# A change to a kernel

A Trainium2 kernel in raw Bass. Each change is traced through the code before it is run; then its result is given, and at the end why.

## The inputs

The reference program's inputs, by name, type and shape:

~~~text
L0_attn_x: float32 [16, 1024, 256]
L0_attn_ln_gamma: float32 [256]
L0_attn_ln_beta: float32 [256]
L0_attn_Wq: float32 [256, 256]
L0_attn_bq: float32 [256]
L0_attn_Wk: float32 [256, 256]
L0_attn_bk: float32 [256]
L0_attn_Wv: float32 [256, 256]
L0_attn_bv: float32 [256]
L0_attn_Wo: float32 [256, 256]
L0_attn_bo: float32 [256]
L0_ffn_combine_weights: float32 [2048, 8]
L0_ffn_top_idx: int32 [512, 8]
L0_ffn_W1: float32 [8, 256, 1024]
L0_ffn_b1: float32 [8, 1024]
L0_ffn_W2: float32 [8, 1024, 256]
L0_ffn_b2: float32 [8, 256]
L0_c: float32 [16, 256]
L0_wmod: float32 [256, 1536]
~~~

## The kernel

This version passes the check below. Parts that the changes do not touch are left out, as marked.

~~~python
from contextlib import ExitStack
import concourse.bass as bass
import numpy as np
from concourse import mybir
F32 = mybir.dt.float32
BF16 = mybir.dt.bfloat16
I32 = mybir.dt.int32
U32 = mybir.dt.uint32
ALU = mybir.AluOpType
ACT = mybir.ActivationFunctionType
AX = mybir.AxisListType
P = 128
HEADS = 16
NG = 4
HG = HEADS // NG
DMA = 16
# ... lines 17 to 25 left out
def reuse(eng, sem, value):
    if not isinstance(value, int) or value > 0:
        eng.wait_ge(sem, value)
# ... lines 29 to 33 left out
def build(nc, a, out):
    x = a["L0_attn_x"]
    B, L, D = x.shape
    DH = D // HEADS
    T = L // P
# ... lines 39 to 41 left out
    SEL = a["L0_ffn_combine_weights"].shape[0]
    C = a["L0_ffn_top_idx"].shape[0]
    FF = a["L0_ffn_W1"].shape[2]
    SB = SEL // L
    assert (DH, KC, ROWS) == (16, 2, 96) and L == 1024 and B % 2 == 0 and SEL == SB * L
# ... lines 47 to 56 left out
    sum_d = nc.dram_tensor("sum_rows", [SEL + P, D], F32, kind="Internal").ap()
    with ExitStack() as outer:
        keep = lambda n, s, d: outer.enter_context(nc.sbuf_tensor(n, s, d))
        ident = keep("ident", [P, P], F32)
        mask = keep("mask", [P, 512], F32)
        wo = keep("wo", [P, KC, D], F32)
        ones3 = keep("ones3", [3, P], BF16)
# ... lines 64 to 66 left out
        stored = [outer.enter_context(nc.semaphore(f"p3_stored{n}")) for n in range(2)]
        with ExitStack() as middle:
            unit0 = FirstUnit(nc, middle, L)
            with ExitStack() as front:
# ... lines 71 to 76 left out
                phase0(nc, a, ps, first, unit0, rsx, nmx, ident, mask, cos_t, sin_t, w_all, wo, bcol, ones3, mods_d, out_bias_d, b2_d,
                       tok_d)
                phase1(nc, x, ps, first, ident, cos_t, sin_t, w_all, bcol, rsx, nmx, unit0, mask, mods_d, q_d, k_d, v_d)
            late = OutputRows(nc, middle, B, L, D)
            phase2(nc, a, B, L, ps, ident, mask, unit0, late, mods_d, out_bias_d, rec_d, q_d, k_d, v_d, max_d, att_d)
            with ExitStack() as back:
                ffn = Chosen(nc, back, a, SB, D)
                phase3(nc, a, ffn, late, stored, ps, ident, wo, ones3, rsx, nmx, mods_d, out_bias_d, b2_d, att_d, rec_d, tok_d, sum_d, out)
                phase4(nc, a, ffn, ps, ident, mask, ones3, tok_d, sum_d, out)
class FirstRows:
    def __init__(self, nc, stack, B, T, D, ring):
        sb = lambda n, s, d: stack.enter_context(nc.sbuf_tensor(n, s, d))
        sem = lambda n: stack.enter_context(nc.semaphore(n))
# ... lines 90 to 99 left out
        self.x_in = tuple(sem(f"p1_x_in{r}") for r in range(ring))
# ... lines 101 to 103 left out
def phase0(nc, a, ps, f, unit0, rsx, nmx, ident, mask, cos_t, sin_t, w_all, wo, bcol, ones3, mods_d, out_bias_d, b2_d, tok_d):
    B, _, D = mods_d.shape
# ... lines 106 to 108 left out
    L = cos_t.shape[1]
    T = L // P
    HALF_DH = DH // 2
    scale = DH ** -0.5
    with ExitStack() as ctx:
        sb = lambda n, s, d: ctx.enter_context(nc.sbuf_tensor(n, s, d))
        sem = lambda n: ctx.enter_context(nc.semaphore(n))
# ... lines 116 to 134 left out
        ob = sb("ob", [B, D], F32)
# ... lines 136 to 154 left out
        stored = sem("p0_stored")
# ... lines 156 to 175 left out
        def _(sp):
            x = a["L0_attn_x"]
            def load_x(b):
                sp.dma_start(f.xin[:, b], x[b].rearrange("(t p) d -> p t d", p=P)).then_inc(f.x_in[b], DMA)
            sp.dma_start(c[:, :], a["L0_c"]).then_inc(c_in, DMA)
            sp.dma_start(ident[:, :], a["const_ident"]).then_inc(c_in, DMA)
# ... lines 182 to 187 left out
            for dst, src in loads:
                sp.dma_start(dst, src).then_inc(loaded, DMA)
# ... lines 190 to 194 left out
            sp.dma_start(mods_d, rows[:, :, :]).then_inc(stored, DMA)
            sp.wait_ge(rows_done, 2)
            sp.dma_start(out_bias_d, ob3[:, :, :]).then_inc(stored, DMA)
            sp.wait_ge(rows_done, 3)
            sp.dma_start(b2_d.rearrange("k (e d) -> e k d", e=E), b2p[:, :, :]).then_inc(stored, DMA)
            sp.wait_ge(stored, 3 * DMA)
            sp.wait_ge(comb, DMA)
        @block.scalar
        def _(act):
            act.wait_ge(c_in, 2 * DMA)
            nc.scalar.activation(e[:, :], c[:, :], ACT.Exp, scale=-1.0).then_inc(exp_done, 1)
            with nc.allow_non_contiguous_dma("one column per contraction chunk or rotation half"):
                for dst, src in small:
                    act.dma_start(dst, src).then_inc(small_in, DMA)
# ... lines 209 to 220 left out
        def _(pool):
# ... lines 222 to 229 left out
            pool.tensor_tensor(sums, f.stx[:, :, 1], f.stx[:, :, 4], ALU.add)
            pool.tensor_tensor(gap, f.stx[:, :, 1], f.stx[:, :, 4], ALU.subtract)
            link(pool.tensor_tensor(spread, f.stx[:, :, 2], f.stx[:, :, 5], ALU.add))
            link(pool.tensor_scalar(half_sum, gap, D / 4.0, None, ALU.mult))
            link(pool.tensor_tensor(gap, gap, half_sum, ALU.mult))
            link(pool.tensor_scalar(half_sum, sums, -0.5, None, ALU.mult))
            pool.tensor_tensor(spread, spread, gap, ALU.add).then_inc(f.agx_done, 1)
            pool.wait_ge(f.rsx_done, 1)
            pool.tensor_tensor(nmx[:, 0, :], half_sum, rsx[:, 0, :], ALU.mult).then_inc(f.statx, 1)
# ... lines 239 to 241 left out
        def _(pe):
            pe.wait_ge(c_in, 2 * DMA)
            pe.wait_ge(silu_done, 1)
            for k in range(KC):
                last = pe.transpose(ps[:, 0, k * B:(k + 1) * B], silu[:, k * P:(k + 1) * P], ident[0:B, 0:B])
# ... lines 247 to 272 left out
            for n in range(2):
                for half in range(2):
                    reuse(pe, tab_copied, 2 * n + half - 1)
                    for t in range(4):
                        last = pe.transpose(ps[:, 6 + half, t * P:(t + 1) * P], rope_x[:, n, 4 * half + t, :], ident[:, :])
                    last.then_inc(tab_done, 1)
        @block.vector
        def _(dve):
# ... lines 281 to 285 left out
            dve.memset(ones3[:, :], 1.0)
            dve.memset(f.eps[:, :], EPS)
            dve.wait_ge(exp_done, 1)
            link(dve.tensor_scalar(e[:, :], e[:, :], 1.0, None, ALU.add))
            link(dve.reciprocal(e[:, :], e[:, :]))
            dve.tensor_tensor(silu[:, :], c[:, :], e[:, :], ALU.mult).then_inc(silu_done, 1)
# ... lines 292 to 294 left out
            dve.wait_ge(f.x_in[0], DMA)
# ... lines 296 to 317 left out
            for k in range(KC):
                dve.tensor_scalar(w_all[:, k, 0:D], w_raw_p[:, k, 0:2, :].rearrange("p c n -> p (c n)"),
                                  gamma[:, k:k + 1], scale, ALU.mult, ALU.mult)
                dve.tensor_scalar(w_all[:, k, D:2 * D], w_raw_p[:, k, 2:4, :].rearrange("p c n -> p (c n)"),
                                  gamma[:, k:k + 1], None, ALU.mult)
                dve.tensor_scalar(w_all[:, k, 2 * D:3 * D], w_raw[:, k, 2 * D:3 * D], gamma[:, k:k + 1], None, ALU.mult)
# ... lines 324 to 327 left out
            link(dve.tensor_scalar(sign[:, :, :], gates, 0.0, 2.0, ALU.is_ge, ALU.mult))
            link(dve.scalar_tensor_tensor(size[:, :, :], gates, -1.0, gates, ALU.mult, ALU.max))
            link(dve.tensor_scalar(size[:, :, :], size[:, :, :], 0.25, None, ALU.max))
            link(dve.scalar_tensor_tensor(rows[:, M_GA:M_GB + 1:M_GB - M_GA, :], sign[:, :, :], -1.0, size[:, :, :],
                                          ALU.add, ALU.mult))
            link(dve.tensor_copy(rows[:, M_SA, :], mod[:, 0, :]))
            link(dve.tensor_copy(rows[:, M_SB, :], mod[:, 3, :]))
            link(dve.tensor_scalar(rows[:, M_CA1, :], mod[:, 1, :], 1.0, None, ALU.add))
            link(dve.tensor_scalar(rows[:, M_CB1, :], mod[:, 4, :], 1.0, None, ALU.add))
            dve.tensor_tensor(rows[:, M_A2, :], rows[:, M_GA, :], rows[:, M_CA1, :], ALU.mult).then_inc(rows_done, 1)
            dve.wait_ge(loaded, LOADED)
            dve.wait_ge(bias_done, 1)
            link(dve.tensor_tensor(bvcol[:, :], ps[:, 5, 0:256:128], bvcol[:, :], ALU.add))
            dve.tensor_copy(bvx[:, :, :], bvcol[:, :].rearrange("p (k o) -> p k o", o=1).to_broadcast([P, KC, B])) \
               .then_inc(bv_spread, 1)
            link(dve.tensor_tensor(ob[:, :], mod[:, 0, :], bo[:, :], ALU.add))
            dve.wait_ge(bv_done, 1)
            link(dve.tensor_tensor(ob[:, :], ps[0:B, 0, 256:512], ob[:, :], ALU.add))
            link(dve.tensor_tensor(ob[:, :], ob[:, :], rows[:, M_GA, :], ALU.mult))
            split3(dve, link, ob[:, :], ob3[:, 0, :], ob_rest[:, :], ob3[:, 1, :], ob3[:, 2, :]).then_inc(rows_done, 1)
            link(dve.tensor_tensor(bcol[:, :], ps[:, 4, 0:512:128], braw[:, :], ALU.add))
            link(dve.tensor_scalar(bcol[:, 0:2], bcol[:, 0:2], scale, None, ALU.mult))
            split3(dve, link, b2row[:, :], b2p[:, 0, :], b2_rest[:, :], b2p[:, 1, :], b2p[:, 2, :]) \
                .then_inc(rows_done, 1)
def phase1(nc, x, ps, f, ident, cos_t, sin_t, w_all, bcol, rsx, nmx, unit0, mask, mods_d, q_d, k_d, v_d):
    B, L, D = x.shape
    T = L // P
# ... lines 355 to 362 left out
    with ExitStack() as ctx:
        sb = lambda n, s, d: ctx.enter_context(nc.sbuf_tensor(n, s, d))
        sem = lambda n: ctx.enter_context(nc.semaphore(n))
# ... lines 366 to 377 left out
        x_in, ones_set = f.x_in, f.ones_set
# ... lines 379 to 430 left out
        def _(sp):
            def load(b):
# ... lines 433 to 437 left out
                if b >= RING:
                    sp.dma_start(xin[:, r], x[b].rearrange("(t p) d -> p t d", p=P)).then_inc(x_in[r], DMA)
                sp.dma_start(mods[:, r], mods_d[b, 0:2, :].partition_broadcast(P)) \
                  .then_inc(mod_in[r], DMA)
            def store(b):
                p = b % 2
                if b == B - 1:
                    save_half(sp, 0, 0, (0, 1))
                    save_half(sp, 1, 0, (0, 1))
                sp.wait_ge(v_copied, b * T + T)
                for g in range(NG):
                    sp.dma_start(v_d[b, g], v_st[:, p, g].rearrange("p t n -> p (t n)")).then_inc(v_stored[p], DMA)
                if b == B - 1:
                    save_half(sp, 0, 1, (0, 1))
                    save_half(sp, 1, 1, (0,))
                else:
                    for which in range(2):
                        save_rows(sp, b, which)
            for b in range(RING + 2):
                load(b)
            for b in range(B):
# ... lines 459 to 464 left out
                store(b)
# ... lines 466 to 471 left out
        def _(dve):
            def take_x(b, k):
                r = b % RING
                if k == 0:
                    dve.wait_ge(x_in[r], (b // RING + 1) * DMA)
                    reuse(dve, agx_done, b)
# ... lines 478 to 483 left out
            def take_h(b, t):
                if t == 0:
                    reuse(dve, agh_done, b)
                if b == 0:
                    dve.wait_ge(h_mul, t + 1)
                    dve.tensor_tensor(h[:, 0, t, :], h[:, 0, t, :], mods[:, 0, M_SA, :], ALU.add).then_inc(first_done, 1)
# ... lines 490 to 493 left out
            def invert_h(b):
                dve.wait_ge(sdh_done, b + 1)
                reuse(dve, xn_done, (b - 1) * T)
                dve.reciprocal(rsh[:, b % 2, :], sd[:, 1, :]).then_inc(rsh_done, 1)
            def multiply(n):
                blk, which = n % NP // 2, n % 2
                dve.wait_ge(qk_done, n + 1)
                reuse(dve, rope_done, n)
                at = slice(blk * W, (blk + 1) * W)
                for e in range(2):
                    c = 2 * which + e
                    dve.scalar_tensor_tensor(m1[:, e, :], half(n, e), bcol[:, c:c + 1], cos_t[:, at], ALU.add, ALU.mult)
                for e in range(2):
                    c = 2 * which + e
                    ins = dve.scalar_tensor_tensor(half(n, e), half(n, e), bcol[:, c:c + 1], sin_t[:, at], ALU.add, ALU.mult)
                ins.then_inc(rope_mul, 1)
            def combine(n):
                dve.wait_ge(rope_mul, n + 1)
                dve.tensor_tensor(half(n, 1), m1[:, 0, :], half(n, 1), ALU.subtract)
                dve.tensor_tensor(half(n, 0), m1[:, 1, :], half(n, 0), ALU.add).then_inc(rope_done, 1)
            def take_rest(n):
                dve.wait_ge(hi_done, n + 1)
                reuse(dve, lo_done, n - 1)
# ... lines 517 to 538 left out
            dve.tensor_copy(unit0.unit_b[:, :], ident[:, :]).then_inc(unit0.consts, 1)
# ... lines 540 to 543 left out
        def _(act):
            def root(b, which, ready, done):
                reuse(act, rsh_done if which else rsx_done, b)
# ... lines 547 to 559 left out
            def copy_x(b, t, last):
                act.wait_ge(xt_done, b * T + last + 1)
                blk, at = t // 4, t % 4
                if at == 0:
                    reuse(act, v_done, (b - 1) * T + 4 * blk + 4)
                nc.scalar.copy(x_t[:, blk, :, at * P:(at + 1) * P],
                               ps[:, PS_X, t % 2 * D:t % 2 * D + D].rearrange("p (k n) -> p k n", k=KC)).then_inc(xt_copied, 1)
            def copy_v(b, t):
                p = b % 2
                act.wait_ge(v_done, b * T + t // 2 * 2 + 2)
                if t == 0:
                    reuse(act, v_stored[p], b // 2 * (DMA * NG))
                dst = v_st[:, p, :, t, :].rearrange("p g (h n) -> p g h n", h=HG)[:, :, :, 0:D // HEADS]
                nc.scalar.copy(dst, ps[:, PS_V, t % 2 * D:t % 2 * D + D].rearrange("p (g h n) -> p g h n", g=NG, h=HG)) \
                  .then_inc(v_copied, 1)
            def high(n):
                act.wait_ge(rope_done, n + 1)
                b = n // NP
                if n % NP == 0:
                    reuse(act, stage_stored[b % 2], b // 2 * (DMA * STORES))
# ... lines 580 to 613 left out
        def _(pool):
            def modulate(b, t):
# ... lines 616 to 618 left out
                reuse(pool, xt_done, (b - 2) * T + t + 1)
                pool.wait_ge(h1_done, b * T + t + 1)
                pool.tensor_tensor(h[:, p, t, :], xin[:, r, t, :], mods[:, r, M_CA1, :], ALU.mult).then_inc(h_mul, 1)
                if b > 0:
                    pool.wait_ge(h_mul, b * T + t + 1)
                    pool.tensor_tensor(h[:, p, t, :], h[:, p, t, :], mods[:, r, M_SA, :], ALU.add).then_inc(h_done, 1)
# ... lines 625 to 629 left out
            def join(b, which, st, ready, count, rooted, done):
                pool.wait_ge(ready, count)
                reuse(pool, rooted, b)
                pool.tensor_tensor(sums[:, which, :], st[:, :, 1], st[:, :, 4], ALU.add)
                pool.tensor_tensor(gap[:, which, :], st[:, :, 1], st[:, :, 4], ALU.subtract)
                link(pool.tensor_tensor(spread[:, which, :], st[:, :, 2], st[:, :, 5], ALU.add))
                link(pool.tensor_scalar(half_sum[:, which, :], gap[:, which, :], D / 4.0, None, ALU.mult))
                link(pool.tensor_tensor(gap[:, which, :], gap[:, which, :], half_sum[:, which, :], ALU.mult))
                link(pool.tensor_scalar(half_sum[:, which, :], sums[:, which, :], -0.5, None, ALU.mult))
                pool.tensor_tensor(spread[:, which, :], spread[:, which, :], gap[:, which, :], ALU.add).then_inc(done, 1)
            def centre(which, nm, rs):
                return pool.tensor_tensor(nm, half_sum[:, which, :], rs, ALU.mult)
# ... lines 642 to 644 left out
            def slot(s):
# ... lines 646 to 656 left out
                if b is not None and k == 0:
                    pool.wait_ge(rsh_done, b + 1)
                    reuse(pool, xn_done, (b - 1) * T)
# ... lines 660 to 669 left out
        def _(pe):
            def turn_x(b, t, first):
                pe.wait_ge(xn_done, b * T + t + 1)
                reuse(pe, xt_copied, b * T + first)
                for k in range(KC):
                    ins = pe.transpose(ps[:, PS_X, t % 2 * D + k * P:t % 2 * D + (k + 1) * P], h[:, b % 2, t, k * P:(k + 1) * P], ident[:, :])
                ins.then_inc(xt_done, 1)
            def project(n):
                b, blk, which = n // NP, n % NP // 2, n % 2
                pe.wait_ge(xt_copied, b * T + 4 * blk + 4)
                reuse(pe, rest_done, n - QR + 1)
# ... lines 681 to 686 left out
            def values(b, t):
                reuse(pe, v_copied, b * T + t // 2 * 2)
# ... lines 689 to 704 left out
class FirstUnit:
    def __init__(self, nc, stack, L):
        T = L // P
# ... lines 708 to 712 left out
        self.ones_set = stack.enter_context(nc.semaphore("p2_ones_set"))
# ... lines 714 to 716 left out
def load_unit(sp, b, g, q, k, v, q_d, k_d, v_d, qk_in, v_in):
    row = lambda d, part, n: d[b, g, part:part + n].rearrange("s (d h) t -> (s d) h t", h=HG)
    for dst, src in (
# ... lines 720 to 722 left out
    ):
        sp.dma_start(dst, src).then_inc(qk_in, DMA)
    sp.dma_start(v[:, :, :, :].rearrange("p t h n -> p (t h n)"), v_d[b, g]).then_inc(v_in, DMA)
INV_STEPS = 5
class OutputRows:
    def __init__(self, nc, stack, B, L, D):
        sb = lambda n, s, d: stack.enter_context(nc.sbuf_tensor(n, s, d))
        sem = lambda n: stack.enter_context(nc.semaphore(n))
        T, KC = L // P, D // P
        self.XR, self.RR = 3, 4
# ... lines 733 to 740 left out
        self.xb = sb("x_b", [P, self.XR, T, D], F32)
        self.a2 = sb("a2_b", [P, self.XR, D], F32)
        self.gate = sb("gate_b", [P, 2, D], F32)
        self.ob = sb("ob_b", [3, 4, D], BF16)
        self.num_in = (sem("p3_num_in0"), sem("p3_num_in1"))
        self.small_in = (sem("p3_small_in0"), sem("p3_small_in1"))
        self.x_in = tuple(sem(f"p3_x_in{r}") for r in range(self.XR))
# ... lines 748 to 750 left out
def load_sums(sp, o, att_d, b):
    reuse(sp, o.inv_step, INV_STEPS * b)
# ... lines 753 to 757 left out
def invert_sums(dve, o, b):
    done = lambda n: INV_STEPS * b + n
    dve.wait_ge(o.den_in, (b + 1) * DMA)
    reuse(dve, o.inv_stored, b * DMA)
# ... lines 762 to 778 left out
def load_residual(sp, o, x, mods_d, b):
    r = b % o.XR
    sp.dma_start(o.xb[:, r], x[b].rearrange("(t p) d -> p t d", p=P)).then_inc(o.x_in[r], DMA)
    sp.dma_start(o.a2[:, r], mods_d[b, M_A2, :].partition_broadcast(P)).then_inc(o.x_in[r], DMA)
def load_gate(sp, o, mods_d, out_bias_d, b):
    sp.dma_start(o.gate[:, b % 2], mods_d[b, M_GA, :].partition_broadcast(P)).then_inc(o.small_in[b % 2], DMA)
    sp.dma_start(o.ob[:, b % 4], out_bias_d[b]).then_inc(o.small_in[b % 2], DMA)
def phase2(nc, a, B, L, ps, ident, mask, unit0, o, mods_d, out_bias_d, rec_d, q_d, k_d, v_d, max_d, att_d):
    T = L // P
# ... lines 788 to 800 left out
    cut = lambda pieces: sum(len(p[1]) for p in pieces if diag(p))
# ... lines 802 to 830 left out
    with ExitStack() as ctx:
        sb = lambda n, s, d: ctx.enter_context(nc.sbuf_tensor(n, s, d))
        sem = lambda n: ctx.enter_context(nc.semaphore(n))
# ... lines 834 to 874 left out
        def _(sp):
# ... lines 876 to 885 left out
            def store(un, c):
                b, g, u = un
                wait_apart(sp, o_copied, u * 2 + c + 1)
                sp.dma_start(att_d[b, g, :, c * HALF:(c + 1) * HALF], o_sb[:, c, :]).then_inc(o_stored[c], DMA)
# ... lines 890 to 893 left out
            def step(un, ahead):
                b, g, u = un
                final = isinstance(b, int) and b == LAST
                if not (isinstance(b, int) and b == 0 and g == 0):
# ... lines 898 to 901 left out
                    store(was, 1)
                if not (final and g == NG - 1):
                    maxima(unit(b, g + 1))
                store(un, 0)
# ... lines 906 to 926 left out
            def epilogue():
                store(unit(LAST, NG - 1), 1)
# ... lines 929 to 962 left out
        def _(dve):
# ... lines 964 to 968 left out
            def negate(un):
# ... lines 970 to 972 left out
                reuse(dve, m_saved, u * DMA - DMA)
                dve.tensor_scalar(hi, src, -1.0, None, ALU.mult).then_inc(m_hi, 1)
                dve.wait_ge(m_hi, u + 1)
                dve.scalar_tensor_tensor(m_rest[:, g % 2, :], src, -1.0, hi, ALU.mult, ALU.subtract).then_inc(m_left, 1)
            def largest(un, s):
# ... lines 978 to 982 left out
                if per == 4:
                    src = ps[:, at:at + 2, :].rearrange("p b (r n) -> p b r n", r=4)
                    dst = m[:, :, 0:8:4].rearrange("p h t -> p t h")
                elif per == 2:
                    src = ps[:, at:at + 2, :].rearrange("p b (r n) -> p (b r) n", r=2)
                    dst = m[:, :, i]
                else:
                    src = ps[:, at:at + 2, 0:w]
                    dst = mx0[:, g % 2, h:h + 2, i - 4] if i >= 4 and k0 == 0 else m[:, h:h + 2, i]
                dve.tensor_reduce(dst, src, AX.X, ALU.max).then_inc(a_free, 1)
# ... lines 993 to 1019 left out
        def _(act):
            def copy_out(un, c):
                b, g, u = un
                act.wait_ge(pv_done, u * NPC + (FIRST_HALF if c == 0 else NPC))
                reuse(act, o_stored[c], u * DMA)
                nc.scalar.copy(o_sb[:, c, :], ps[:, PS_O, :]).then_inc(o_copied, 1)
            def exp(un, i):
                b, g, u = un
                w = width(PIECES[i])
                for h in range(HG):
                    n = i * HG + h
                    act.wait_ge(b_ready, u * NEXP + n + 1)
                    if h == 0:
                        reuse(act, pv_done, u * NPC + i - RING + 1)
# ... lines 1034 to 1046 left out
        def _(pe):
            def fill(un, n, first=False):
# ... lines 1049 to 1058 left out
                if half == 0 and s - 2 == TURN:
                    reuse(pe, m_left, u)
                elif half == 0:
                    reuse(pe, a_free, u * NR + (real(s - 2) + 1 if s >= 2 else s - 1))
# ... lines 1063 to 1074 left out
            def turn_max(un):
                b, g, u = un
                pe.wait_ge(max_done, u + 1)
                pe.transpose(ps[0:HG * T, PS_A + 2 * (TURN % 2), 0:P], mx[:, g % 2].rearrange("p h t -> p (h t)"),
                             ident[:, :]).then_inc(turned, 1)
            def scores_for_exp(un, i, h):
# ... lines 1081 to 1084 left out
                reuse(pe, exp_done, earlier(u, g, n, NEXP))
# ... lines 1086 to 1089 left out
            def weigh(un, i):
                b, g, u = un
                c, blocks = PIECES[i]
                if i == 0:
                    pe.wait_ge(v_in[g], b * DMA + DMA)
                    reuse(pe, o_copied, u * 2)
# ... lines 1096 to 1119 left out
                            fill(ahead, n)
                        if ahead is None and un[1] == NG - AHEAD and n == 4:
                            pe.wait_ge(a_free, B * NG * NR)
                            turn_max(unit(LAST, NG - 1))
                    if i >= LAG:
                        weigh(un, i - LAG)
                    elif not first:
                        weigh(prior(un), NPC + i - LAG)
            prologue()
            for u in range(B * NG):
                step(unit(0, u), unit(0, u + AHEAD) if u + AHEAD < B * NG else None, first=(u == 0))
            for i in range(NPC - LAG, NPC):
                weigh(unit(LAST, NG - 1), i)
class Chosen:
    def __init__(self, nc, stack, a, SB, D):
        sb = lambda n, s, d: stack.enter_context(nc.sbuf_tensor(n, s, d))
        sem = lambda n: stack.enter_context(nc.semaphore(n))
        SEL, E = a["L0_ffn_combine_weights"].shape
        C, FF = a["L0_ffn_top_idx"].shape[0], a["L0_ffn_W1"].shape[2]
        KC, FT = D // P, FF // P
        self.SB, self.E, self.CT, self.NT = SB, E, C // P, SEL // P
        self.x2 = sb("x2_all", [P, self.NT, D], F32)
        self.mods = sb("mods_4", [P, SB, 3, D], F32)
        self.idx = sb("idx", [P, self.CT, E], I32)
        self.spare = sb("spare", [P, 1], F32)
        self.zero = sb("zero_rows", [P, D], F32)
        self.b1r = sb("b1r", [E * FT, P], F32)
        self.b2 = sb("b2", [3, E * D], BF16)
        self.w1 = sb("w1", [P, 2, KC, FF], F32)
        self.w2 = sb("w2", [P, 2, FT, D], F32)
        self.gx = sb("gx", [P, 2, self.CT, D + E], F32)
        self.loaded = sem("ffn_loaded")
        self.w_in = (sem("ffn_w_in0"), sem("ffn_w_in1"))
        self.g_in = (sem("ffn_g_in0"), sem("ffn_g_in1"))
        self.spare_in = sem("ffn_spare_in")
        self.h_stored = sem("ffn_h_stored")
        self.LOADED = DMA * (4 + SB)
def gather(pool, f, tok_d, e):
    for c in range(f.CT):
        pool.indirect_dma_start(
            f.gx[:, e % 2, c, :], None, tok_d,
            bass.IndirectOffsetOnAxis(ap=f.idx[:, c, e:e + 1].bitcast(U32), axis=0)).then_inc(f.g_in[e % 2], DMA)
def load_expert(sp, a, f, e, part):
    if part == 0:
        sp.dma_start(f.w1[:, e % 2], a["L0_ffn_W1"][e].rearrange("(k p) f -> p k f", p=P)).then_inc(f.w_in[e % 2], DMA)
    else:
        sp.dma_start(f.w2[:, e % 2], a["L0_ffn_W2"][e].rearrange("(f p) d -> p f d", p=P)).then_inc(f.w_in[e % 2], DMA)
def phase3(nc, a, ffn, o, stored, ps, ident, wo, ones3, rsx, nmx, mods_d, out_bias_d, b2_d, att_d, rec_d, tok_d, sum_d, out):
    x = a["L0_attn_x"]
    B, L, D = x.shape
    NT = ffn.NT
    SEL = NT * P
    T = L // P
    KC = D // P
    DH = D // HEADS
    HALF = L // 2
    SB = (sum_d.shape[0] - P) // L
    PS_R, PS_C = 0, 2
    XR, CR, RR = o.XR, 4, o.RR
    FIRST_H = NT + 6
    LAST_H = SB + (FIRST_H + 2 * NT + 2) // T + 1
    NQ = 2 * KC
    SPREAD_AT, NORM_AT = (0, 1, 3, 4), (1, 2, 4, 5)
    with ExitStack() as ctx:
        sb = lambda n, s, d: ctx.enter_context(nc.sbuf_tensor(n, s, d))
        sem = lambda n: ctx.enter_context(nc.semaphore(n))
        pair = lambda n: (sem(n + "0"), sem(n + "1"))
        num, rec, rows, xb, a2, gate, ob = o.num, o.rec, o.rows, o.xb, o.a2, o.gate, o.ob
        num_in, small_in, x_in, rec_in = o.num_in, o.small_in, o.x_in, o.rec_in
        st = sb("st4", [P, NT, 6], F32)
        ag = sb("ag4", [P, NT, 2], F32)
        sd = sb("sd4", [P, NT], F32)
        rs = sb("rs4", [P, NT], F32)
        nm = sb("nm4", [P, NT], F32)
        eps = sb("eps4", [P, 1], F32)
        st_done, ag_done, sd_done, nm_done = sem("p3_st"), sem("p3_ag"), sem("p3_sd"), sem("p3_nm")
        eps_set, zero_set = sem("p3_eps"), sem("p3_zero")
        xn_done, h_mul, h_done = sem("p3_xn"), sem("p3_h_mul"), sem("p3_h")
        n_t = sb("n_t", [P, 2, KC, L], F32)
        res = sb("res_b", [P, 2, T, D], F32)
# ... lines 1200 to 1206 stand in the diff
        def _(sp):
            def load_rec(b):
                reuse(sp, spread, (b - RR + 1) * NQ)
                load_inverse(sp, o, rec_d, b)
            def load_num(b):
# ... lines 1212 to 1228 stand in the diff
                      .then_inc(ffn.loaded, DMA)
                with nc.allow_non_contiguous_dma("a few indices per row"):
                    sp.dma_start(ffn.idx[:, :, :], a["L0_ffn_top_idx"].rearrange("(c p) e -> p c e", p=P)) \
                      .then_inc(ffn.loaded, DMA)
                    sp.dma_start(ffn.spare[:, :], a["const_iota"][0:P].rearrange("(p o) -> p o", o=1)) \
                      .then_inc(ffn.loaded, DMA)
                sp.dma_start(ffn.b1r[:, :], a["L0_ffn_b1"].rearrange("e (f p) -> (e f) p", p=P)).then_inc(ffn.loaded, DMA)
                sp.dma_start(ffn.b2[:, :], b2_d).then_inc(ffn.loaded, DMA)
                sp.wait_ge(zero_set, 1)
                sp.dma_start(sum_d[SEL:SEL + P], ffn.zero[:, :]).then_inc(ffn.spare_in, DMA)
            load_sums(sp, o, att_d, B - 1)
            for b in range(B):
                if b + 2 < B:
                    load_small(b + 2)
                    load_num(b + 2)
                if b + XR - 1 < B and b >= 1:
                    load_x(b + XR - 1)
                if b == 1:
                    save_inverse(sp, o, rec_d, B - 1)
                if b + 3 < B:
                    load_rec(b + 3)
                if b == 1:
                    load_chosen()
                if 5 <= b < 9:
                    load_expert(sp, a, ffn, (b - 5) // 2, (b - 5) % 2)
# ... lines 1254 to 1260 stand in the diff
                sp.wait_ge(ffn.g_in[p], DMA * ffn.CT)
            sp.wait_ge(ffn.loaded, ffn.LOADED)
            sp.wait_ge(ffn.spare_in, DMA)
        @block.vector
        def _(dve):
            def scale_weights(b):
                p = b % 2
                dve.wait_ge(small_in[p], (b // 2 + 1) * 2 * DMA)
                reuse(dve, c_done, (b - 1) * T)
                for k in range(KC):
                    ins = dve.tensor_tensor(wg[:, p, k, :], wo[:, k, :], gate[:, p, :], ALU.mult)
                ins.then_inc(wg_done, 1)
            def normalise(b, q):
                k, half = q % KC, q // KC
                at = slice(half * HALF, (half + 1) * HALF)
                if q == 0:
                    dve.wait_ge(num_in[b % 2], (b // 2 + 1) * KC * DMA)
                    reuse(dve, c_done, (b - 1) * T)
                dve.wait_ge(spread, b * NQ + q + 1)
                dve.tensor_tensor(n_t[:, b % 2, k, at], num[:, b % 2, k, at], ps[:, PS_R + q % 2, :], ALU.mult) \
                   .then_inc(norm_done, 1)
            def finish(b, t):
                n = b * T + t
                if t == 0:
                    reuse(dve, stored[b % 2], b // 2 * DMA)
                dve.wait_ge(c_done, n + 1)
                dve.wait_ge(r_done, n + 1)
                dst = ffn.x2[:, n, :] if b < SB else x2[:, b % 2, t, :]
                dve.tensor_tensor(dst, ps[:, PS_C + n % CR, 0:D], res[:, b % 2, t, :], ALU.add).then_inc(x2_done, 1)
            def prepare(e):
                if e == 0:
                    dve.memset(eps[:, :], EPS).then_inc(eps_set, 1)
                if 0 <= e < NT:
                    dve.wait_ge(x2_done, e + 1)
                    dve.bn_stats(st[:, e, :], ffn.x2[:, e, :]).then_inc(st_done, 1)
                if 1 <= e <= NT:
                    dve.wait_ge(st_done, e)
                    dve.bn_aggr(ag[:, e - 1, :], st[:, e - 1, :]).then_inc(ag_done, 1)
                if e == NT + 4:
                    dve.wait_ge(sd_done, 1)
                    dve.reciprocal(rs[:, :], sd[:, :]).then_inc(nm_done, 1)
                    dve.wait_ge(nm_done, 1)
                    dve.wait_ge(ag_done, NT)
                    dve.scalar_tensor_tensor(nm[:, :], ag[:, :, 0], -1.0, rs[:, :], ALU.mult, ALU.mult).then_inc(nm_done, 1)
                n, late = divmod(e - FIRST_H, 2)
                if late == 1 and 0 <= n - 1 < NT:
                    dve.wait_ge(h_mul, n)
                    dve.tensor_tensor(ffn.x2[:, n - 1, :], ffn.x2[:, n - 1, :], ffn.mods[:, (n - 1) // T, 0, :], ALU.add) \
                       .then_inc(h_done, 1)
            scale_weights(0)
            for q in range(NQ):
                normalise(0, q)
            for b in range(B):
                if b + 1 < B:
                    scale_weights(b + 1)
                for t in range(T):
                    if t == 1 and b == 0:
                        invert_sums(dve, o, B - 1)
                    finish(b, t)
                    prepare((b - SB) * T + t)
                    if t in NORM_AT and b + 1 < B:
                        normalise(b + 1, NORM_AT.index(t))
        @block.scalar
        def _(act):
            def first_norm(b, t):
                p = b % 2
                if t == 0:
                    act.wait_ge(x_in[b % XR], (b // XR + 1) * 2 * DMA)
# ... lines 1329 to 1334 stand in the diff
                    act.wait_ge(ag_done, NT)
                    nc.scalar.activation(sd[:, :], ag[:, :, 1], ACT.Sqrt, bias=eps[:, :]).then_inc(sd_done, 1)
                n, late = divmod(e - FIRST_H, 2)
                if late == 0 and 0 <= n < NT:
                    if n == 0:
                        act.wait_ge(nm_done, 2)
                    if n % T == 0:
                        act.wait_ge(stored[n // T], DMA)
                    nc.scalar.activation(ffn.x2[:, n, :], ffn.x2[:, n, :], ACT.Identity, bias=nm[:, n:n + 1],
                                         scale=rs[:, n:n + 1]).then_inc(xn_done, 1)
            for b in range(B):
# ... lines 1346 to 1351 stand in the diff
                p = b % 2
# ... lines 1353 to 1361 stand in the diff
                    if n == 0:
                        pool.wait_ge(ffn.loaded, ffn.LOADED)
                    pool.wait_ge(xn_done, n + 1)
                    pool.tensor_tensor(ffn.x2[:, n, :], ffn.x2[:, n, :], ffn.mods[:, n // T, 1, :], ALU.mult) \
                        .then_inc(h_mul, 1)
            pool.memset(ffn.zero[:, :], 0.0).then_inc(zero_set, 1)
            for b in range(B):
                for t in range(T):
                    residual(b, t)
                    scale((b - SB) * T + t)
                if b in (LAST_H + 2, LAST_H + 3):
                    if b == LAST_H + 2:
                        pool.wait_ge(ffn.h_stored, DMA)
                    gather(pool, ffn, tok_d, b - LAST_H - 2)
        @block.tensor
        def _(pe):
            def spread_rec(b, q):
                k, half = q % KC, q // KC
                n = b * NQ + q
                if q == 0:
                    pe.wait_ge(rec_in[b % RR], (b // RR + 1) * DMA)
                reuse(pe, norm_done, n - 1)
                mine = rows[:, k * (HEADS // KC):(k + 1) * (HEADS // KC), :].rearrange("p h n -> p (h n)")
                pe.matmul(ps[:, PS_R + q % 2, :], mine, rec[:, b % RR, half * HALF:(half + 1) * HALF],
                          start=True, stop=True).then_inc(spread, 1)
            def product(b, t):
# ... lines 1388 to 1397 stand in the diff
                ins.then_inc(c_done, 1)
            pe.wait_ge(o.rows_done, 1)
            for q in range(NQ):
                spread_rec(0, q)
            for b in range(B):
                for t in range(T):
                    product(b, t)
                    if t in SPREAD_AT and b + 1 < B:
                        spread_rec(b + 1, SPREAD_AT.index(t))
def phase4(nc, a, ffn, ps, ident, mask, ones3, tok_d, sum_d, out):
    SEL, W = tok_d.shape
    D = sum_d.shape[1]
    SB = ffn.SB
    E = W - D
    C = a["L0_ffn_top_idx"].shape[0]
    FF = a["L0_ffn_W1"].shape[2]
    KC, CT, FT, NT = D // P, C // P, FF // P, SEL // P
    PER_B = NT // SB
    PS_X, PS_H, PS_Y, PS_S, PS_I = 0, 2, 4, 6, 7
    YR = 8
    assert SB == 2
    mods, idx, spare, b1r, b2, w1, w2, gx = ffn.mods, ffn.idx, ffn.spare, ffn.b1r, ffn.b2, ffn.w1, ffn.w2, ffn.gx
    loaded, w_in, g_in = ffn.loaded, ffn.w_in, ffn.g_in
    with ExitStack() as ctx:
        sb = lambda n, s, d: ctx.enter_context(nc.sbuf_tensor(n, s, d))
        sem = lambda n: ctx.enter_context(nc.semaphore(n))
        pair = lambda n: (sem(n + "0"), sem(n + "1"))
        idxf = sb("idxf", [P, E * CT], F32)
        b1 = sb("b1", [P, E * FT], F32)
        gx_t = sb("gx_t", [P, KC, C], F32)
        hid = sb("hid", [P, FT, C], F32)
        second = sb("second", [P, E * CT], F32)
        first = sb("first", [P, E * CT], F32)
        later = sb("later", [P, P], F32)
        same = sb("same", [P, 2, CT, P], F32)
        twice = sb("twice", [P, CT, P], F32)
        again = sb("again", [P, E * CT], F32)
        away = sb("away", [P, E * CT], F32)
        dest = sb("dest", [P, E * CT], I32)
        gate1 = sb("gate1", [P, 2, D], F32)
        gate = sb("gate4", [P, 2, D], F32)
        y = sb("y", [P, 2, D], F32)
        ys = sb("ys", [P, YR, D], F32)
        chain = sem("p4_chain")
        b1_done, b1_copied = sem("p4_b1"), sem("p4_b1_copied")
        idx_ready = sem("p4_idx_ready")
        gt_done, gt_copied = sem("p4_gt"), sem("p4_gt_copied")
        hid_done, act_done = sem("p4_hid"), sem("p4_act")
        y_done, y_scaled = sem("p4_y"), sem("p4_y_scaled")
        id_done, same_done, twice_done = sem("p4_id"), sem("p4_same"), sem("p4_twice")
        dest_chain, dest_done = sem("p4_dest_chain"), sem("p4_dest")
        gate_mul, gate_done = sem("p4_gate_mul"), sem("p4_gate")
        s_done, s_copied, added = sem("p4_s"), sem("p4_s_copied"), sem("p4_added")
        moved = sem("p4_moved")
        block = ctx.enter_context(nc.Block())
        @block.sync
        def _(sp):
            for e in range(2, E):
                sp.wait_ge(y_done, (e - 1) * CT)
                for part in range(2):
                    load_expert(sp, a, ffn, e, part)
            sp.wait_ge(added, DMA * E * CT)
            sp.dma_start(out[0:SB].rearrange("b (n p) d -> (b n) (p d)", p=NT),
                         sum_d[0:SEL].rearrange("(n p) d -> n (p d)", p=NT)).then_inc(moved, DMA)
            sp.wait_ge(moved, DMA)
        @block.gpsimd
        def _(pool):
            def add(e, c):
                n = e * CT + c
                if c == 0:
                    pool.wait_ge(dest_done, e + 1)
                pool.wait_ge(s_copied, n + 1)
                if n:
                    pool.wait_ge(added, DMA * n)
                pool.indirect_dma_start(
                    sum_d, bass.IndirectOffsetOnAxis(ap=dest[:, n:n + 1].bitcast(U32), axis=0),
                    ys[:, n % YR, :], None, compute_op=ALU.add).then_inc(added, DMA)
            for e in range(E):
                for c in range(CT):
                    if c == CT - 1 and e + 2 < E:
                        pool.wait_ge(y_scaled, (e + 1) * CT)
                        gather(pool, ffn, tok_d, e + 2)
                    add(e, c)
        @block.vector
        def _(dve):
            dve.wait_ge(loaded, ffn.LOADED)
# ... lines 1484 to 1489 left out
            dve.tensor_scalar(second[:, :], idxf[:, :], float(SEL // SB), None, ALU.is_ge).then_inc(chain, 1)
            dve.tensor_scalar(first[:, :], idxf[:, :], float(SEL // SB), None, ALU.is_lt).then_inc(chain, 1)
            dve.tensor_scalar(away[:, :], idxf[:, :], -1.0, spare[:, :], ALU.mult, ALU.add).then_inc(chain, 1)
            dve.wait_ge(chain, 4)
            dve.tensor_scalar(away[:, :], away[:, :], float(SEL), None, ALU.add).then_inc(chain, 1)
            def repeats(e):
# ... lines 1496 to 1503 left out
                dve.tensor_tensor(twice[:, :, :], same[:, e % 2],
                                  later[:, :].rearrange("p (o n) -> p o n", o=1).to_broadcast([P, CT, P]),
                                  ALU.mult).then_inc(twice_done, 1)
# ... lines 1507 to 1511 left out
                dve.tensor_tensor(again[:, own], again[:, own], away[:, own], ALU.mult).then_inc(dest_chain, 1)
                dve.wait_ge(dest_chain, 3 * e + 2)
                dve.tensor_tensor(again[:, own], again[:, own], idxf[:, own], ALU.add).then_inc(dest_chain, 1)
                dve.wait_ge(dest_chain, 3 * e + 3)
                dve.tensor_copy(dest[:, own], again[:, own]).then_inc(dest_done, 1)
            def gate_rows(n):
                if n >= 2:
                    dve.wait_ge(y_scaled, n - 1)
                dve.tensor_scalar(gate1[:, n % 2, :], mods[:, 1, 2, :], second[:, n:n + 1], None, ALU.mult) \
                   .then_inc(gate_mul, 1)
                dve.wait_ge(gate_mul, n + 1)
                dve.scalar_tensor_tensor(gate[:, n % 2, :], mods[:, 0, 2, :], first[:, n:n + 1], gate1[:, n % 2, :],
                                         ALU.mult, ALU.add).then_inc(gate_done, 1)
            for e in range(E):
# ... lines 1526 to 1532 left out
                for c in range(CT):
# ... lines 1534 to 1539 left out
                    dve.scalar_tensor_tensor(y[:, n % 2, :], ps[:, PS_Y + c % 2, 0:D], gx[:, e % 2, c, D + e:D + e + 1],
                                             gate[:, n % 2, :], ALU.mult, ALU.mult).then_inc(y_scaled, 1)
# ... lines 1542 to 1563 left out
        def _(pe):
            pe.wait_ge(loaded, ffn.LOADED)
            pe.transpose(ps[:, PS_S, 0:E * FT], b1r[:, :], ident[0:E * FT, 0:E * FT]).then_inc(b1_done, 1)
            def turn(e):
                pe.wait_ge(g_in[e % 2], DMA * CT * (e // 2 + 1))
                for c in range(CT):
# ... lines 1570 to 1572 left out
                    for k in range(KC):
                        ins = pe.transpose(ps[:, PS_X + c % 2, k * P:(k + 1) * P], gx[:, e % 2, c, k * P:(k + 1) * P],
                                           ident[:, :])
                    ins.then_inc(gt_done, 1)
            def spread(e):
# ... lines 1578 to 1581 left out
                for c in range(CT):
                    n = e * CT + c
                    ins = pe.transpose(ps[:, PS_I, c * P:(c + 1) * P], idxf[:, n:n + 1].to_broadcast([P, P]), ident[:, :])
# ... lines 1585 to 1593 left out
            for e in range(E):
# ... lines 1595 to 1610 left out
                for c in range(CT):
# ... lines 1612 to 1615 left out
                    pe.matmul(o, ones3[:, :], b2[:, e * D:(e + 1) * D], start=True, stop=False)
# ... lines 1617 to 1639 left out
def kernel(**inputs):
# ... lines 1641 to 1648 left out
    B, L, D = arrays['L0_attn_x'].shape
# ... lines 1650 to 1656 left out
~~~

## The check

Each version is built for the chip and then run in the instruction-level simulator with its race detector on. The run must end, and the outputs must be finite and agree with the reference within bounds. A version can fail by a data race, a semaphore race, a deadlock, NaN or inf, wrong values, a read of memory that it has not written, or a refusal by the build. The simulator fills memory that was never written with NaN and refuses most reads of bytes that still belong to an earlier tile.

## Change 1, to the kernel above

~~~diff
--- before.py
+++ after.py
@@ -1200,7 +1200,7 @@
         wg = sb("wg", [P, 2, KC, D], F32)
         x2 = sb("x2", [P, 2, T, D], F32)
         spread, norm_done, wg_done = sem("p3_spread"), sem("p3_norm"), sem("p3_wg")
-        r_norm, r_mul, r_done = sem("p3_r_norm"), sem("p3_r_mul"), sem("p3_r")
+        r_norm, r_done = sem("p3_r_norm"), sem("p3_r")
         c_done, x2_done = sem("p3_c"), sem("p3_x2")
         block = ctx.enter_context(nc.Block())
         @block.sync
@@ -1212,17 +1212,13 @@
                 reuse(sp, norm_done, (b - 1) * NQ)
                 load_numerators(sp, o, att_d, b)
             def load_x(b):
+                reuse(sp, c_done, (b - XR) * T + T)
                 reuse(sp, r_done, (b - XR) * T + T)
                 load_residual(sp, o, x, mods_d, b)
             def load_small(b):
                 reuse(sp, wg_done, b - 1)
                 reuse(sp, c_done, (b - 3) * T)
                 load_gate(sp, o, mods_d, out_bias_d, b)
-            def store(b):
-                sp.wait_ge(x2_done, b * T + T)
-                dst = sum_d[b * L:(b + 1) * L] if b < SB else out[b]
-                rows2 = ffn.x2[:, b * T:(b + 1) * T, :] if b < SB else x2[:, b % 2]
-                sp.dma_start(dst.rearrange("(t p) d -> p t d", p=P), rows2).then_inc(stored[b % 2], DMA)
             def load_chosen():
                 for b in range(SB):
                     sp.dma_start(ffn.mods[:, b], mods_d[b, M_SB:M_GB + 1, :].partition_broadcast(P)) \
@@ -1254,7 +1250,6 @@
                 if b == LAST_H:
                     sp.wait_ge(h_done, NT)
                     sp.dma_start(tok_d[:, 0:D].rearrange("(n p) d -> p n d", p=P), ffn.x2[:, :, :]).then_inc(ffn.h_stored, DMA)
-                store(b)
             for p in range(2):
                 sp.wait_ge(stored[p], DMA * (B // 2))
                 sp.wait_ge(ffn.w_in[p], 2 * DMA)
@@ -1329,6 +1324,11 @@
                 reuse(act, x2_done, (b - 2) * T + t + 1)
                 nc.scalar.activation(res[:, p, t, :], xb[:, b % XR, t, :], ACT.Identity, bias=nmx[:, b, t:t + 1],
                                      scale=rsx[:, b, t:t + 1]).then_inc(r_norm, 1)
+            def store(b):
+                act.wait_ge(x2_done, b * T + T)
+                dst = sum_d[b * L:(b + 1) * L] if b < SB else out[b]
+                rows2 = ffn.x2[:, b * T:(b + 1) * T, :] if b < SB else x2[:, b % 2]
+                act.dma_start(dst.rearrange("(t p) d -> p t d", p=P), rows2).then_inc(stored[b % 2], DMA)
             def choose(e):
                 if e == NT + 2:
                     act.wait_ge(eps_set, 1)
@@ -1346,6 +1346,10 @@
                 for t in range(T):
                     first_norm(b, t)
                     choose((b - SB) * T + t)
+                if b >= 2:
+                    store(b - 2)
+            store(B - 2)
+            store(B - 1)
         @block.gpsimd
         def _(pool):
             def residual(b, t):
@@ -1353,9 +1357,7 @@
                 pool.wait_ge(r_norm, b * T + t + 1)
                 if t == 0:
                     pool.wait_ge(x_in[b % XR], (b // XR + 1) * 2 * DMA)
-                pool.tensor_tensor(res[:, p, t, :], res[:, p, t, :], a2[:, b % XR, :], ALU.mult).then_inc(r_mul, 1)
-                pool.wait_ge(r_mul, b * T + t + 1)
-                pool.tensor_tensor(res[:, p, t, :], res[:, p, t, :], xb[:, b % XR, t, :], ALU.add).then_inc(r_done, 1)
+                pool.tensor_tensor(res[:, p, t, :], res[:, p, t, :], a2[:, b % XR, :], ALU.mult).then_inc(r_done, 1)
             def scale(e):
                 n, late = divmod(e - FIRST_H, 2)
                 if late == 1 and 0 <= n < NT:
@@ -1388,10 +1390,12 @@
                 n = b * T + t
                 if t == 0:
                     pe.wait_ge(wg_done, b + 1)
+                    pe.wait_ge(x_in[b % XR], (b // XR + 1) * 2 * DMA)
                     pe.wait_ge(norm_done, b * NQ + NQ)
                 reuse(pe, x2_done, n - CR + 1)
                 c = ps[:, PS_C + n % CR, 0:D]
-                pe.matmul(c, ones3[:, :], ob[:, b % 4, :], start=True, stop=False)
+                pe.matmul(c, ident[:, :], xb[:, b % XR, t, :], start=True, stop=False)
+                pe.matmul(c, ones3[:, :], ob[:, b % 4, :], start=False, stop=False)
                 for k in range(KC):
                     ins = pe.matmul(c, n_t[:, b % 2, k, t * P:(t + 1) * P], wg[:, b % 2, k, :], start=False,
                                     stop=(k == KC - 1))
~~~

### Trace

1. The diff, in its order.
   - Semaphore `r_mul` goes; `r_norm` and `r_done` stay.
   - `load_x` on SP gains a reuse wait on `c_done` before refilling `xb`/`a2` slot `b % XR`.
   - `store` leaves SP, taking its wait `x2_done >= b * T + T` and its increments of `stored[b % 2]`.
   - SP's batch loop no longer calls `store(b)`.
   - ACT gains `store(b)`, with the same wait, source, destination and semaphore.
   - ACT's loop calls `store(b - 2)` after all T passes of batch b, for b >= 2; two tail stores follow.
   - Pool's `residual` keeps the multiply by `a2` and drops the add of `xb`.
   - PE's `product` waits on `x_in` and adds a matmul `ident` by `xb` that opens the group in bank `PS_C + n % CR`; the `ones3` matmul becomes `start=False`.

2. Constants. L is 1024, so T = 8. Phase 4 asserts `SB == 2`. `SEL == SB * L` gives 2048, so NT = 16. `FIRST_H = NT + 6` = 22. `LAST_H` = 2 + (22 + 32 + 2) // 8 + 1 = 2 + 7 + 1 = 10. The gathers stand at batches 12 and 13, so the kernel is meant for B of at least 14, and the loops pass well beyond batch 4.

3. `r_mul` removed. Its increment and its wait both stood in the `residual` lines that the diff removes. `finish` waits `r_done >= n + 1`, now raised by the multiply itself. The in-place multiply waits `r_norm >= b * T + t + 1`, raised by ACT's write of the same `res` tile. That handover is ordered.

4. Refilling `xb`. Is any reader unguarded? The readers are ACT's first normalisation and the new PE matmul. For `load_x(3)`, issued at SP trip b = 1, the waits are `c_done >= (3 - 3) * 8 + 8` = 8 and `r_done >= 8`. The eighth `c_done` is the last matmul of `product(0, 7)`, and matmuls complete in program order, so the `xb` matmuls of batch 0 are over. `r_done` 8 implies `r_norm` 8, hence ACT's reads, and it also covers Pool's reads of `a2`. Both kinds of reader are covered.

5. Who fills `xb` for the new matmul? `load_residual` raises `x_in[r]` twice per batch. For b = 0 the PE wait is 1 * 2 * 16 = 32; for b = 3 it is 64 on `x_in[0]`. The preload calls for batches 0 to 2 are in left-out lines, but ACT waits on exactly the same counts. The full count needs both DMAs.

6. Is the matmul legal and right? `ident` is [128, 128] F32 in SBUF and `xb[:, r, t, :]` is [128, 256] F32. The output is 256 fp32 columns, 1 KiB, inside one bank. As the Trainium skill's PSUM page states, the first matmul of the group clears the written bits and overwrites, and the rest accumulate, so one `start=True` at the head is the correct form. The sum is xb + bias + projection, and `finish` adds norm * a2: the same expression as before. The slot is guarded by `x2_done >= n - 3`. The values close.

7. Semaphore `stored`. Can two stores on one parity satisfy one wait? `store(3)` waits `x2_done >= 32`, and `finish(3, 0)` has waited `stored[1] >= 1 * 16`, so `store(1)` is complete first. The even parity chains alike through `finish(b, 0)`. No shared count is in flight. The waits in `choose` for `n // T` come at e = 22 (b = 4, t = 6) and e = 38 (b = 6, t = 6); `store(0)` and `store(1)` were issued at the ends of trips 2 and 3, so they can be met if those points are reached.

8. Can ACT's new position for stores block DVE? `finish(b, 0)` has `reuse(dve, stored[b % 2], b // 2 * DMA)`.
   - b = 0 and 1: the value is 0, so there is no wait.
   - b = 2: DVE needs `stored[0] >= 16`, from `store(0)`, which ACT issues after `first_norm(2, 7)` and `choose(7)`. `first_norm(2, 7)` waits `x2_done >= 8`, already produced by batch 0. The visible `choose` branches need e = 18, or e >= 22, so nothing holds ACT there. Trip 2 proceeds.
   - b = 3: DVE needs `stored[1] >= 16`, from `store(1)` after ACT's trip 3, where e runs 8 to 15. `first_norm(3, 7)` needs `x2_done >= 16`, available. Trip 3 proceeds.

9. Trip b = 4, the same question. DVE at `finish(4, 0)` waits `stored[0] >= 4 // 2 * 16` = 32. Its contributors are `store(0)` and `store(2)`, 16 each. ACT calls `store(2)` only after its whole t loop of b = 4. Within that loop e = (4 - 2) * 8 + t, so t = 2 gives e = 18 = `NT + 2`. The branch `if e == NT + 2` waits for `eps_set`, then `act.wait_ge(ag_done, NT)`, which is 16, before the Sqrt that writes `sd`.

10. Who raises `ag_done` to 16? DVE's `prepare(e)` does, for `1 <= e <= NT`, one increment per e, so the sixteenth is at e = 16. DVE reaches it through `prepare((b - SB) * T + t)` with b = 4, t = 0. In the DVE loop `finish(b, t)` stands before `prepare(...)`, so `prepare(16)` comes after `finish(4, 0)`. After DVE's trip 3 (last e = 15) `ag_done` is 15, one short.

11. The cycle: DVE at `finish(4, 0)` waits for 32 on `stored[0]`; `store(2)` is behind ACT's `choose(18)`; `choose(18)` waits for 16 on `ag_done`; the sixteenth increment is behind `finish(4, 0)` on DVE. Could another issuer raise `stored[0]`? The removed SP call was the other source, and the diff moves it wholly to ACT. In the old order SP issued `store(2)` at its trip 2, independently of ACT's choice branch. Could the DMA have been queued earlier? ACT executes its stream in order and is stopped before that instruction. The cycle does not depend on timing.

12. Could some fault be met earlier? The first batches in steps 4 to 8 are ordered and give finite values. SP's `c_done` wait at trip 1 needs only `product(0, 7)`, which depends on `x_in`, `wg_done`, `norm_done` and `x2_done`, all progressing for batch 0. No space is added.

13. Forecast: the residual matmul and its buffer reuse hold, but moving the store behind ACT's batch loop closes a certain cycle between ACT and DVE in batch 4. The run should stop there on every schedule, before any output comparison.

Verdict before the run: it deadlocks (chance of passing: 3 in 100).

### Result

The version deadlocked.

~~~text
DeadlockException: Deadlock detected!
simulate(): machine quiescent with 50 timeline(s) still parked — deadlock:
  core 0 I-34155: parked on SemWait { wait: SyncWait { sync_type: semaphore, id: 225, ant_name: Some("p3_norm"), wait_mode: sem_ge_imm, wait_value: Some(24), wait_reg: None }, receive_overhead_ns: 0 }
  core 0 I-34533: parked on SemWait { wait: SyncWait { sync_type: semaphore, id: 100, ant_name: Some("p3_stored0"), wait_mode: sem_ge_imm, wait_value: Some(32), wait_reg: None }, receive_overhead_ns: 11 }
  core 0 I-35087: parked on SemWait { wait: SyncWait { sync_type: semaphore, id: 216, ant_name: Some("p3_ag"), wait_mode: sem_ge_imm, wait_value: Some(16), wait_reg: None }, receive_overhead_ns: 8 }
  core 0 I-35411: parked on SemWait { wait: SyncWait { sync_type: semaphore, id: 227, ant_name: Some("p3_r_norm"), wait_mode: sem_ge_imm, wait_value: Some(36), wait_reg: None }, receive_overhead_ns: 35 }
[cut]
~~~

## Trying a fix

Step 11 names the cycle. `p3_stored0` at 32 is DVE in `finish(4, 0)`; `p3_ag` at 16 is ACT in `choose(18)`; `p3_r_norm` at 36 is Pool behind ACT. The message is cut. `store(b - 2)` must precede the t loop, still on ACT.

~~~diff
--- before.py
+++ after.py
@@ -1344,9 +1344,9 @@
                                          scale=rs[:, n:n + 1]).then_inc(xn_done, 1)
             for b in range(B):
+                if b >= 2:
+                    store(b - 2)
                 for t in range(T):
                     first_norm(b, t)
                     choose((b - SB) * T + t)
-                if b >= 2:
-                    store(b - 2)
             store(B - 2)
             store(B - 1)
~~~

At the head of trip b the store needs only `x2_done >= (b - 1) * T`, which rests on ACT's finished trips. So `store(2)` precedes `choose(18)`, and `finish(4, 0)` and then `prepare(16)` can run. Each store follows the completed store of its parity, so the counts hold, and no space is added. What remains is a fault hidden in later batches: the `xb` matmul's values, or an ordering that SP's removed waits once supplied. Chance of passing: 87 in 100.

The patched version passed the check.

The pass confirms that `store(2)` issued ahead of `choose(18)` cures the cycle, with the stores still on ACT; the patched version was not run on a chip. The cause says that the store "must precede the t loop". It is enough that it precedes `choose` at t = 2 of trip 4, so a place inside the loop, after `first_norm(b, 1)`, would do too. The chosen place also orders more than the cure needs: `first_norm(b, 0)` now stands behind all of batch b - 2, not its first tile.

## Why change 1 failed

The rule comes from the code: a wait in one engine's stream holds back everything after it, a store's DMA included. Before the change SP issued the stores, and no wait in SP's stream up to `store(2)` needed `choose(18)`. A chip would hang too (not run), since each engine has its own instruction stream and semaphore waits are real; the Trainium skill's hang page lists unsatisfiable waits as a cause.

The trace in hindsight. The forecast was right, by the real cause. Step 11 decided it, joining the wait of step 9 to the count of step 10; both hold. Step 5 rested on left-out preload lines; since the run got into batch 4 and the patched version passed, the first three loads are settled for the simulator. That pass, with the new `xb` matmul and the dropped Pool add kept, also bears out steps 3, 4 and 6 there.

To carry over. When a DMA store moves to another engine's queue, list every wait that now stands before it in that stream, and check, for each trip, whether any of them needs, directly or through another engine, something that its engine does only after a wait for that store's own increment.
